# A change to a kernel

A Trainium2 kernel in Tile for eight cores. Each change is traced through the code before it is run; then its result is given, and at the end why.

## The inputs

From the reference program:

~~~python
kernel_name = 'mk_sandwich_d1_jaxref_r8_ff4196'
~~~

The reference program's inputs, by name, type and shape, before any split over the cores:

~~~text
L0_attn_x: bfloat16 [16, 512, 128]
L0_attn_Wq: bfloat16 [128, 128]
L0_attn_Wk: bfloat16 [128, 128]
L0_attn_Wv: bfloat16 [128, 128]
L0_attn_Wo: bfloat16 [128, 128]
L0_attn_W_down_kv: bfloat16 [128, 32]
L0_attn_W_up_k: bfloat16 [32, 128]
L0_attn_W_up_v: bfloat16 [32, 128]
L0_ffn_wq: bfloat16 [128, 128]
L0_ffn_wk: bfloat16 [128, 128]
L0_ffn_wv: bfloat16 [128, 128]
L0_ffn_wo: bfloat16 [128, 128]
L0_ffn_w_router: bfloat16 [128, 8]
L0_ffn_wg: bfloat16 [8, 128, 384]
L0_ffn_wu: bfloat16 [8, 128, 384]
L0_ffn_wd: bfloat16 [8, 384, 128]
L0_ffn_g1: bfloat16 [128]
L0_ffn_g2: bfloat16 [128]
~~~

## The kernel

This version passes the check below.

~~~python
import numpy as np
from concourse import mybir
F32 = mybir.dt.float32
BF16 = mybir.dt.bfloat16
F16 = mybir.dt.float16
ALU = mybir.AluOpType
ACTF = mybir.ActivationFunctionType
AX = mybir.AxisListType
P = "L0_attn_"
Q = "L0_ffn_"
def input_shard_spec():
    return {"L0_attn_x": (("core_a", "core_b", "hbm"), None, None)}
def _tables():
    t = np.arange(512, dtype=np.float64) - 256.0
    ep = np.broadcast_to(np.exp(1e-4 * t), (128, 512))
    em = np.broadcast_to(np.exp(-1e-4 * t), (128, 512))
    k = np.arange(128)[:, None]
    q = np.arange(128)[None, :]
    cfix = np.minimum(1.0, np.exp(-2e-4 * (k - q)))
    p = np.arange(128)
    mask = ((p[:, None] % 32) // 8 == np.arange(4)[None, :]).astype(np.float64)
    ones = (p % 32 == 8).astype(np.float64)[:, None]
    first = np.concatenate([ep, em, cfix, mask, ones], axis=1).astype(np.float32)
    inv = 1.0 / 10000.0 ** (np.arange(0, 8, 2, dtype=np.float32) / 8)
    ang = np.arange(512, dtype=np.float32)[None, :] * inv[p % 4][:, None]
    rope = np.concatenate([np.cos(ang), np.sin(ang)], axis=1).astype(np.float32)
    sel = np.zeros((128, 4, 128), np.float16)
    pat = np.zeros((128, 4, 128), np.float16)
    for i in range(4):
        for j in range(4):
            for d in range(8):
                sel[32 * i + 8 * j + d, j, 32 * i + d] = 1.0
                pat[32 * i + 8 * j + d, j, 32 * i + 8] = -0.35
    half = np.concatenate([np.eye(128, dtype=np.float16), sel.reshape(128, 512), pat.reshape(128, 512)], axis=1)
    return np.ascontiguousarray(first), np.ascontiguousarray(rope), np.ascontiguousarray(half)
def kernel(tc, ins, outs):
    nc = tc.nc
    V, G, A, T = nc.vector, nc.gpsimd, nc.scalar, nc.tensor
    out = outs[0]
    first_np, rope_np, half_np = _tables()
    d_first = nc.inline_tensor(first_np, name="tab_first")
    d_rope = nc.inline_tensor(rope_np, name="tab_rope")
    d_half = nc.inline_tensor(half_np, name="tab_half")
    from contextlib import ExitStack
    with ExitStack() as es:
        cp = es.enter_context(tc.sbuf_pool(name="const", bufs=1))
        wp = es.enter_context(tc.sbuf_pool(name="work", bufs=2))
        pp = es.enter_context(tc.psum_pool(name="psum", bufs=1))
        def ct(shape, dt, name):
            return cp.tile(shape, dt, name=name, tag=name)
        def wt(shape, dt, tag, bufs=2):
            return wp.tile(shape, dt, name=tag, tag=tag, bufs=bufs)
        def ps(tag, shape, dt=F32, bufs=1):
            return pp.tile(shape, dt, name=tag, tag=tag, bufs=bufs)
        xt = ct([128, 8, 128], BF16, "xt")
        xin = ins[P + "x"]
        for b in range(2):
            for h in range(2):
                eng = nc.sync if h == 0 else nc.scalar
                eng.dma_start(
                    out=xt[:, 4 * b + 2 * h : 4 * b + 2 * h + 2, :],
                    in_=xin[b, 256 * h : 256 * h + 256, :].rearrange("(c p) d -> p c d", p=128),
                )
        tab16 = ct([128, 1152], F16, "tab16")
        G.dma_start(out=tab16[:], in_=d_half[:, :])
        ident = tab16[:, 0:128]
        wk = ct([128, 128], BF16, "wk")
        wv = ct([128, 128], BF16, "wv")
        wdn = ct([128, 32], BF16, "wdn")
        wq = ct([128, 128], BF16, "wq")
        wuk = ct([32, 128], BF16, "wuk")
        wuv = ct([32, 128], BF16, "wuv")
        for t, n in ((wk, "Wk"), (wv, "Wv"), (wdn, "W_down_kv"), (wq, "Wq"), (wuk, "W_up_k"), (wuv, "W_up_v")):
            nc.sync.dma_start(out=t[:], in_=ins[P + n][:, :])
        tab32 = ct([128, 1157], F32, "tab32")
        nc.scalar.dma_start(out=tab32[:], in_=d_first[:, :])
        Ep, Em = tab32[:, 0:512], tab32[:, 512:1024]
        cfix = tab32[:, 1024:1152]
        kmask = tab32[:, 1152:1156]
        onesr = tab32[:, 1156:1157]
        wo1 = ct([128, 128], BF16, "wo1")
        wo2 = ct([128, 128], BF16, "wo2")
        for t, n in ((wo1, P + "Wo"), (wo2, Q + "wo")):
            src = ins[n][:, :].rearrange("(i j d) n -> j i d n", i=4, j=4)
            for j in range(4):
                nc.sync.dma_start(out=t[32 * j : 32 * j + 32, :], in_=src[j])
        rope = ct([128, 1024], F32, "rope")
        nc.sync.dma_start(out=rope[:], in_=d_rope[:, :])
        cosT, sinT = rope[:, 0:512], rope[:, 512:1024]
        w2 = {}
        for n in ("wq", "wk", "wv"):
            w2[n] = ct([128, 128], BF16, "w2" + n)
            nc.sync.dma_start(out=w2[n][:], in_=ins[Q + n][:, :])
        gg = ct([128, 2], BF16, "gg")
        nc.sync.dma_start(out=gg[:, 0:1], in_=ins[Q + "g1"][:].rearrange("(p o) -> p o", o=1))
        nc.sync.dma_start(out=gg[:, 1:2], in_=ins[Q + "g2"][:].rearrange("(p o) -> p o", o=1))
        wr = ct([128, 8], BF16, "wr")
        nc.sync.dma_start(out=wr[:], in_=ins[Q + "w_router"][:, :])
        wg = ct([128, 8, 384], BF16, "wg")
        wu = ct([128, 8, 384], BF16, "wu")
        wd = ct([128, 8, 3, 128], BF16, "wd")
        nc.sync.dma_start(out=wg[:], in_=ins[Q + "wg"][:, :, :].rearrange("x d h -> d x h"))
        nc.sync.dma_start(out=wu[:], in_=ins[Q + "wu"][:, :, :].rearrange("x d h -> d x h"))
        for hc in range(3):
            nc.sync.dma_start(
                out=wd[:, :, hc, :], in_=ins[Q + "wd"][:, 128 * hc : 128 * hc + 128, :].rearrange("x p d -> p x d")
            )
        nhalf = ct([128, 8], F32, "nhalf")
        G.memset(nhalf[:], -0.5)
        wuvp = ct([32, 4, 4, 8], BF16, "wuvp")
        G.tensor_copy(out=wuvp[:], in_=wuv[:].rearrange("p (i j d) -> p j i d", i=4, j=4))
        wvp = ct([128, 4, 4, 8], BF16, "wvp")
        G.tensor_copy(out=wvp[:], in_=w2["wv"][:].rearrange("p (i j d) -> p j i d", i=4, j=4))
        rot = {}
        for n in ("wq", "wk"):
            rot[n] = ct([128, 16, 8], BF16, "rot" + n)
            src = w2[n][:].rearrange("p (h e) -> p h e", e=8)
            G.tensor_scalar(rot[n][:, :, 0:4], src[:, :, 4:8], -1.0, None, ALU.mult)
            G.tensor_copy(out=rot[n][:, :, 4:8], in_=src[:, :, 0:4])
        gf = ct([128, 2], F32, "gf")
        G.tensor_copy(out=gf[:], in_=gg[:])
        identb = ct([128, 128], BF16, "identb")
        V.tensor_copy(out=identb[:], in_=ident)
        wkv = ct([128, 128], F16, "wkv")
        wkvT = ct([128, 128], F16, "wkvT")
        V.tensor_tensor(wkv[:], wk[:], wv[:], ALU.add)
        pt = ps("mm", [128, 512], F16, 2)
        T.transpose(pt[:, 0:128], wkv[:], ident)
        V.tensor_copy(out=wkvT[:], in_=pt[:, 0:128])
        acomp = ct([128, 32], F16, "acomp")
        pm = ps("mm", [128, 512], F32, 2)
        T.matmul(pm[:, 0:32], wkvT[:], wdn[:], start=True, stop=True)
        V.tensor_copy(out=acomp[:], in_=pm[:, 0:32])
        recall = ct([128, 2, 2, 64], F32, "recall")
        def ln_stats(mv, srcs, tag):
            for c, s in enumerate(srcs):
                st = wt([128, 6], F32, "st", 4)
                V.bn_stats(st[:], s)
                V.bn_aggr(mv[:, c, :], st[:])
        def power(dst, src, n):
            G.tensor_tensor(dst, src, nhalf[:, 0:n], ALU.pow)
        x1 = ct([128, 8, 128], F32, "x1")
        yv = ct([128, 8, 128], F32, "yv")
        hv = ct([128, 8, 128], F32, "hv")
        res = ct([128, 8, 128], BF16, "res")
        SC1 = 1.0 / (float(np.sqrt(np.float32(128.0))) + 1e-8)
        SC2 = float(8 ** -0.5)
        def transpose_to(dst, src, n, scale=None):
            pt = ps("mm", [128, 512], F16, 2)
            for c in range(n):
                T.transpose(pt[:, 128 * c : 128 * c + 128], src[:, c, :], ident)
            if scale is None:
                V.tensor_copy(out=dst, in_=pt[:, 0 : 128 * n])
            else:
                V.tensor_scalar(dst, pt[:, 0 : 128 * n], scale, None, ALU.mult)
        ynTs = {}
        def layer1(b):
            xb = xt[:, 4 * b : 4 * b + 4, :]
            mv = wt([128, 4, 2], F32, "mv")
            ln_stats(mv, [xb[:, c, :] for c in range(4)], "a")
            ve = wt([128, 4], F32, "ve")
            G.tensor_scalar(ve[:], mv[:, :, 1], 1e-5, None, ALU.add)
            r = wt([128, 4], F32, "r")
            power(r[:], ve[:], 4)
            xn = wt([128, 4, 128], F16, "xn")
            for c in range(4):
                V.tensor_scalar(xn[:, c, :], xb[:, c, :], mv[:, c, 0:1], r[:, c : c + 1], ALU.subtract, ALU.mult)
            xnT = wt([128, 512], F16, "xnT")
            transpose_to(xnT[:], xn, 4)
            pl = ps("mm", [128, 512], F32, 2)
            T.matmul(pl[0:32, :], acomp[:], xnT[:], start=True, stop=True)
            latT = wt([32, 512], F16, "latT")
            V.tensor_copy(out=latT[:], in_=pl[0:32, :])
            pk = ps("mm", [128, 512], F32, 2)
            T.matmul(pk[:], wuk[:], latT[:], start=True, stop=True)
            kk = []
            for s, e in enumerate((Ep, Em)):
                kc = wt([128, 512], F16, "kc")
                V.tensor_tensor(kc[:], pk[:], e, ALU.mult)
                km = wt([128, 4, 512], F16, "km%d" % s)
                for j in range(4):
                    V.tensor_scalar(km[:, j, :], kc[:], kmask[:, j : j + 1], None, ALU.mult)
                kk.append(km)
            pq = ps("mm", [128, 512], F32, 2)
            T.matmul(pq[:], wq[:], xnT[:], start=True, stop=True)
            qq = []
            for s, e in enumerate((Em, Ep)):
                qs = wt([128, 512], F16, "qs%d" % s)
                V.tensor_tensor(qs[:], pq[:], e, ALU.mult)
                qq.append(qs)
            pv_ = ps("mm", [128, 512], F32, 2)
            for c in range(4):
                T.matmul(pv_[:, 128 * c : 128 * c + 128], latT[:, 128 * c : 128 * c + 128], wuvp[:].rearrange("p a b c -> p (a b c)"), start=True, stop=True)
            v1 = wt([128, 4, 16, 9], F16, "v1")
            G.memset(v1[:, :, :, 8:9], 1.0)
            V.tensor_copy(out=v1[:].rearrange("p c s e -> p (c s) e")[:, :, 0:8], in_=pv_[:].rearrange("p (a e) -> p a e", e=8))
            o1 = wt([128, 4, 128], F16, "o")
            for hh in range(2):
                pv = ps("pv", [128, 4, 8, 9], F32, 1)
                started = False
                for jj in range(2):
                    j = 2 * hh + jj
                    for c in range(4):
                        for ip in range(2):
                            sc = ps("sc", [128, 2, 512], F32, 2)
                            for u in range(2):
                                i = 2 * ip + u
                                rows = slice(32 * i, 32 * i + 32)
                                kc_ = slice(128 * c, 128 * c + 128)
                                T.matmul(sc[:, u, 128 * c : 512], kk[0][rows, j, kc_], qq[0][rows, 128 * c : 512], start=True, stop=True)
                                if c:
                                    T.matmul(sc[:, u, 0 : 128 * c], kk[1][rows, j, kc_], qq[1][rows, 0 : 128 * c], start=True, stop=True)
                            dg = sc[:, :, 128 * c : 128 * c + 128]
                            V.tensor_tensor(dg, dg, cfix.unsqueeze(1).to_broadcast([128, 2, 128]), ALU.mult)
                            pr = wt([128, 2, 512], BF16, "pr", 4)
                            A.activation(pr[:], sc[:], ACTF.Exp, scale=SC1)
                            for u in range(2):
                                i = 2 * ip + u
                                for qc in range(4):
                                    T.matmul(
                                        pv[:, qc, jj * 4 + i, :], pr[:, u, 128 * qc : 128 * qc + 128], v1[:, c, j * 4 + i, :],
                                        start=not started, stop=(c == 3), skip_group_check=True,
                                    )
                                    started = True
                rc = recall[:, 0, b, 32 * hh : 32 * hh + 32].rearrange("p (q s) -> p q s", q=4)
                V.reciprocal(rc, pv[:, :, :, 8])
                V.tensor_tensor(
                    o1[:].rearrange("p c (h s e) -> p c h s e", h=2, e=8)[:, :, hh],
                    pv[:, :, :, 0:8], rc.unsqueeze(3).to_broadcast([128, 4, 8, 8]), ALU.mult,
                )
            oT = wt([128, 512], F16, "oT")
            transpose_to(oT[:], o1, 4)
            pa = ps("mm", [128, 512], F32, 2)
            for c in range(4):
                T.matmul(pa[:, 128 * c : 128 * c + 128], oT[:, 128 * c : 128 * c + 128], wo1[:], start=True, stop=True)
            mv = wt([128, 4, 2], F32, "mv")
            ln_stats(mv, [pa[:, 128 * c : 128 * c + 128] for c in range(4)], "b")
            ve = wt([128, 4], F32, "ve")
            G.tensor_scalar(ve[:], mv[:, :, 1], 1e-5, None, ALU.add)
            r = wt([128, 4], F32, "r")
            power(r[:], ve[:], 4)
            t1 = wt([128, 4, 128], F32, "t1")
            for c in range(4):
                V.tensor_scalar(t1[:, c, :], pa[:, 128 * c : 128 * c + 128], mv[:, c, 0:1], r[:, c : c + 1], ALU.subtract, ALU.mult)
            x1b = x1[:, 4 * b : 4 * b + 4, :]
            V.tensor_tensor(x1b, t1[:], xb, ALU.add)
            mv2 = wt([128, 4, 2], F32, "mv2")
            ln_stats(mv2, [x1b[:, c, :] for c in range(4)], "c")
            ve2 = wt([128, 2, 4], F32, "ve2")
            G.tensor_scalar(ve2[:, 0, :], mv2[:, :, 1], 1e-5, None, ALU.add)
            G.tensor_scalar(ve2[:, 1, :], mv2[:, :, 1], 1.0 + 1e-6, 1e-11, ALU.mult, ALU.add)
            r2 = wt([128, 2, 4], F32, "r2")
            power(r2[:].rearrange("p a b -> p (a b)"), ve2[:].rearrange("p a b -> p (a b)"), 8)
            yn = wt([128, 4, 128], F16, "yn")
            for c in range(4):
                V.tensor_scalar(yn[:, c, :], x1b[:, c, :], mv2[:, c, 0:1], r2[:, 1, c : c + 1], ALU.subtract, ALU.mult)
                G.tensor_scalar(yv[:, 4 * b + c, :], x1b[:, c, :], mv2[:, c, 0:1], r2[:, 0, c : c + 1], ALU.subtract, ALU.mult)
            ynT = wt([128, 512], F16, "ynT")
            transpose_to(ynT[:], yn, 4, gf[:, 0:1])
            ynTs[b] = ynT
        hnTs = {}
        def layer2(b):
            ynT = ynTs[b]
            rp = {}
            for n in ("wk", "wq"):
                pa = ps("mm", [128, 512], F32, 2)
                T.matmul(pa[:], w2[n][:], ynT[:], start=True, stop=True)
                ta = wt([128, 512], F32, "ta")
                V.tensor_tensor(ta[:], pa[:], cosT, ALU.mult)
                pb = ps("mm", [128, 512], F32, 2)
                T.matmul(pb[:], rot[n][:].rearrange("p a b -> p (a b)"), ynT[:], start=True, stop=True)
                tb = wt([128, 512], F32, "tb")
                V.tensor_tensor(tb[:], pb[:], sinT, ALU.mult)
                z = wt([128, 512], F16, "rp" + n)
                V.tensor_tensor(z[:], ta[:], tb[:], ALU.add)
                rp[n] = z
            kmx = wt([128, 1], F32, "kmx")
            V.tensor_reduce(kmx[:], rp["wk"][:], AX.X, ALU.max, apply_absolute_value=True)
            mst = wt([128, 512], F16, "mst")
            V.tensor_scalar(mst[:], tab16[:, 640:1152], kmx[:, 0:1], None, ALU.mult)
            qab = wt([128, 512], F16, "qab")
            V.scalar_tensor_tensor(qab[:], rp["wq"][:], -1.0, rp["wq"][:], ALU.mult, ALU.max)
            kx = wt([128, 4, 512], F16, "kx")
            qx = wt([128, 4, 512], F16, "qx")
            for j in range(4):
                sel = tab16[:, 128 + 128 * j : 256 + 128 * j]
                pe_ = ps("mm", [128, 512], F32, 2)
                T.matmul(pe_[:], sel, rp["wk"][:], start=True, stop=True)
                V.tensor_scalar(kx[:, j, :], pe_[:], onesr, None, ALU.add)
                pe_ = ps("mm", [128, 512], F32, 2)
                T.matmul(pe_[:], sel, rp["wq"][:], start=True, stop=False)
                T.matmul(pe_[:], mst[:, 128 * j : 128 * j + 128], qab[:], start=False, stop=True)
                V.tensor_copy(out=qx[:, j, :], in_=pe_[:])
            pv_ = ps("mm", [128, 512], F32, 2)
            for c in range(4):
                T.matmul(pv_[:, 128 * c : 128 * c + 128], ynT[:, 128 * c : 128 * c + 128], wvp[:].rearrange("p a b c -> p (a b c)"), start=True, stop=True)
            v2 = wt([128, 4, 16, 9], F16, "v1")
            G.memset(v2[:, :, :, 8:9], 1.0)
            V.tensor_copy(out=v2[:].rearrange("p c s e -> p (c s) e")[:, :, 0:8], in_=pv_[:].rearrange("p (a e) -> p a e", e=8))
            hnT = wt([128, 512], F16, "hnT")
            hnTs[b] = hnT
            for qh in range(2):
                q0 = 256 * qh
                banks = []
                for c in range(2 * qh + 1):
                    banks.append([(c, 0, 0, 256), (c, 1, 256, 256)])
                    banks.append([(c, 2, 0, 256), (c, 3, 256, 256)])
                cl = 2 * qh + 1
                banks.append([(cl, j, 128 * j, 128) for j in range(4)])
                pv = ps("pv", [128, 2, 16, 9], F32, 1)
                started = False
                for bk in banks:
                    for ip in range(2):
                        sc = ps("sc", [128, 2, 512], F32, 2)
                        for u in range(2):
                            i = 2 * ip + u
                            rows = slice(32 * i, 32 * i + 32)
                            for c, j, off, w in bk:
                                qs = q0 + 256 - w
                                T.matmul(sc[:, u, off : off + w], kx[rows, j, 128 * c : 128 * c + 128], qx[rows, j, qs : qs + w], start=True, stop=True)
                        pr = wt([128, 2, 512], BF16, "pr", 4)
                        A.activation(pr[:], sc[:], ACTF.Exp, scale=SC2)
                        c0, _, _, w0 = bk[0]
                        n = len(bk)
                        if c0 >= 2 * qh:
                            dv = pr[:].rearrange("p u (n w) -> p u n w", n=n)[:, :, :, 0:128]
                            G.affine_select(
                                out=dv, in_=dv, pattern=[[0, 2], [0, n], [1, 128]], compare_op=ALU.is_ge, fill=0.0, base=0, channel_multiplier=-1
                            )
                        for u in range(2):
                            i = 2 * ip + u
                            for c, j, off, w in bk:
                                for qi in range(2):
                                    if qi < 2 - w // 128:
                                        continue
                                    o = off + 128 * (qi - (2 - w // 128))
                                    T.matmul(
                                        pv[:, qi, j * 4 + i, :], pr[:, u, o : o + 128], v2[:, c, j * 4 + i, :],
                                        start=not started, stop=(c == 2 * qh + qi), skip_group_check=True,
                                    )
                                    started = True
                rc = recall[:, 1, b, 32 * qh : 32 * qh + 32].rearrange("p (q s) -> p q s", q=2)
                V.reciprocal(rc, pv[:, :, :, 8])
                o2 = wt([128, 2, 128], F16, "o2")
                V.tensor_tensor(
                    o2[:].rearrange("p c (s e) -> p c s e", e=8),
                    pv[:, :, :, 0:8], rc.unsqueeze(3).to_broadcast([128, 2, 16, 8]), ALU.mult,
                )
                oT = wt([128, 256], F16, "o2T")
                transpose_to(oT[:], o2, 2)
                pa = ps("mm", [128, 512], F32, 2)
                for c in range(2):
                    T.matmul(pa[:, 128 * c : 128 * c + 128], oT[:, 128 * c : 128 * c + 128], wo2[:], start=True, stop=True)
                ch = 4 * b + 2 * qh
                hb = hv[:, ch : ch + 2, :]
                V.tensor_tensor(hb, pa[:, 0:256].rearrange("p (c d) -> p c d", d=128), yv[:, ch : ch + 2, :], ALU.add)
                mv = wt([128, 2, 2], F32, "mvh")
                ln_stats(mv, [hb[:, c, :] for c in range(2)], "d")
                ms = wt([128, 2], F32, "ms")
                V.tensor_tensor(ms[:], mv[:, :, 0], mv[:, :, 0], ALU.mult)
                V.scalar_tensor_tensor(ms[:], ms[:], 1e-6, mv[:, :, 1], ALU.add, ALU.add)
                rr = wt([128, 2], F32, "rr")
                power(rr[:], ms[:], 2)
                hn = wt([128, 2, 128], F16, "hn")
                for c in range(2):
                    V.tensor_scalar(hn[:, c, :], hb[:, c, :], rr[:, c : c + 1], None, ALU.mult)
                transpose_to(hnT[:, q0 : q0 + 256], hn, 2, gf[:, 1:2])
        def moe(b):
            hnT = hnTs[b]
            pl = ps("mm", [128, 512], F32, 2)
            for c in range(4):
                T.matmul(pl[:, 8 * c : 8 * c + 8], hnT[:, 128 * c : 128 * c + 128], wr[:], start=True, stop=True)
            lg = wt([128, 4, 8], F32, "lg")
            V.tensor_copy(out=lg[:], in_=pl[:, 0:32].rearrange("p (c x) -> p c x", x=8))
            m1 = wt([128, 4], F32, "m1")
            V.tensor_reduce(m1[:], lg[:], AX.X, ALU.max)
            m1b = m1[:].unsqueeze(2).to_broadcast([128, 4, 8])
            ld = wt([128, 4, 8], F32, "ld")
            V.tensor_tensor(ld[:], lg[:], m1b, ALU.subtract)
            eq = wt([128, 4, 8], F32, "eq")
            V.tensor_scalar(eq[:], ld[:], 0.0, -1e30, ALU.is_ge, ALU.mult)
            V.tensor_tensor(eq[:], eq[:], ld[:], ALU.add)
            m2 = wt([128, 4], F32, "m2")
            V.tensor_reduce(m2[:], eq[:], AX.X, ALU.max)
            sl = wt([128, 4, 8], F32, "sl")
            V.tensor_tensor(sl[:], ld[:], m2[:].unsqueeze(2).to_broadcast([128, 4, 8]), ALU.is_ge)
            ex = wt([128, 4, 8], F32, "ex")
            A.activation(ex[:], ld[:], ACTF.Exp)
            V.tensor_tensor(ex[:], ex[:], sl[:], ALU.mult)
            sm = wt([128, 4], F32, "sm")
            V.tensor_reduce(sm[:], ex[:], AX.X, ALU.add)
            V.reciprocal(sm[:], sm[:])
            cb = wt([128, 4, 8], F16, "cb")
            V.tensor_tensor(cb[:], ex[:], sm[:].unsqueeze(2).to_broadcast([128, 4, 8]), ALU.mult)
            acc = ps("acc", [128, 4, 128], F32, 1)
            for x in range(8):
                pc = ps("mm", [128, 512], F32, 2)
                for c in range(4):
                    T.matmul(pc[:, 128 * c : 128 * c + 128], cb[:, c, x : x + 1].to_broadcast([128, 128]), ident, start=True, stop=True)
                xs = wt([128, 512], F16, "xs")
                V.tensor_tensor(xs[:], hnT[:], pc[:], ALU.mult)
                for hc in range(3):
                    hs = slice(128 * hc, 128 * hc + 128)
                    gu = ps("sc", [128, 2, 512], F32, 2)
                    T.matmul(gu[:, 0, :], wg[:, x, hs], hnT[:], start=True, stop=True)
                    T.matmul(gu[:, 1, :], wu[:, x, hs], xs[:], start=True, stop=True)
                    sg = wt([128, 512], F16, "sg", 3)
                    A.activation(sg[:], gu[:, 0, :], ACTF.Silu)
                    hh = wt([128, 512], F16, "hh", 3)
                    V.tensor_tensor(hh[:], sg[:], gu[:, 1, :], ALU.mult)
                    for c in range(4):
                        T.matmul(
                            acc[:, c, :], hh[:, 128 * c : 128 * c + 128], wd[:, x, hc, :],
                            start=(x == 0 and hc == 0 and c == 0), stop=(x == 7 and hc == 2), skip_group_check=True,
                        )
            hb = hv[:, 4 * b : 4 * b + 4, :]
            f = wt([128, 4, 128], F32, "f")
            V.tensor_tensor(f[:], acc[:], hb, ALU.add)
            mv = wt([128, 4, 2], F32, "mv")
            ln_stats(mv, [f[:, c, :] for c in range(4)], "e")
            ve = wt([128, 4], F32, "ve")
            G.tensor_scalar(ve[:], mv[:, :, 1], 1e-5, None, ALU.add)
            r = wt([128, 4], F32, "r")
            power(r[:], ve[:], 4)
            for c in range(4):
                V.tensor_scalar(f[:, c, :], f[:, c, :], mv[:, c, 0:1], r[:, c : c + 1], ALU.subtract, ALU.mult)
            V.tensor_tensor(res[:, 4 * b : 4 * b + 4, :], f[:], x1[:, 4 * b : 4 * b + 4, :], ALU.add)
        layer1(0)
        layer1(1)
        layer2(0)
        layer2(1)
        moe(0)
        moe(1)
        every = ct([128, 8, 1024], BF16, "every")
        with tc.collective(replica_groups=[list(range(8))], shared_outs=[every[:]], sems=1) as cc:
            (recv,) = cc.sems
            cc.remote_dma_broadcast_einops(every[:], res[:].rearrange("p c d -> p (c d)"), remote_sem=recv, repeat="R p f -> S p R f")
            cc.wait_inc(recv, 16, acquire=[every[:]])
        ov = out[:, :, :].rearrange("(r b) (c p) d -> p r b c d", b=2, p=128)
        ev = every[:].rearrange("p r (b c d) -> p r b c d", b=2, d=128)
        for r in range(8):
            eng = nc.sync if r % 2 == 0 else nc.scalar
            eng.dma_start(out=ov[:, r].rearrange("p b c d -> p (b c) d") if False else ov[:, r], in_=ev[:, r])
~~~

## The check

Each version is built for the chip and then run in the instruction-level simulator with its race detector on. The run must end, and the outputs must be finite and agree with the reference within bounds. A version can fail by a data race, a semaphore race, a deadlock, NaN or inf, wrong values, a read of memory that it has not written, or a refusal by the build. The simulator fills memory that was never written with NaN and refuses most reads of bytes that still belong to an earlier tile. Tile gives a tile its slot at its first write; tiles of one tag take their slots in the order in which the code first writes them, while other ready work may be reordered; a deadlock over slots is found when the kernel is built.

## Change 1, to the kernel above

~~~diff
--- before.py
+++ after.py
@@ -11,16 +11,13 @@
 def input_shard_spec():
     return {"L0_attn_x": (("core_a", "core_b", "hbm"), None, None)}
 def _tables():
-    t = np.arange(512, dtype=np.float64) - 256.0
-    ep = np.broadcast_to(np.exp(1e-4 * t), (128, 512))
-    em = np.broadcast_to(np.exp(-1e-4 * t), (128, 512))
     k = np.arange(128)[:, None]
     q = np.arange(128)[None, :]
     cfix = np.minimum(1.0, np.exp(-2e-4 * (k - q)))
     p = np.arange(128)
     mask = ((p[:, None] % 32) // 8 == np.arange(4)[None, :]).astype(np.float64)
     ones = (p % 32 == 8).astype(np.float64)[:, None]
-    first = np.concatenate([ep, em, cfix, mask, ones], axis=1).astype(np.float32)
+    first = np.concatenate([cfix, mask, ones], axis=1).astype(np.float32)
     inv = 1.0 / 10000.0 ** (np.arange(0, 8, 2, dtype=np.float32) / 8)
     ang = np.arange(512, dtype=np.float32)[None, :] * inv[p % 4][:, None]
     rope = np.concatenate([np.cos(ang), np.sin(ang)], axis=1).astype(np.float32)
@@ -50,34 +47,56 @@
             return cp.tile(shape, dt, name=name, tag=name)
         def wt(shape, dt, tag, bufs=2):
             return wp.tile(shape, dt, name=tag, tag=tag, bufs=bufs)
-        def ps(tag, shape, dt=F32, bufs=1):
-            return pp.tile(shape, dt, name=tag, tag=tag, bufs=bufs)
+        PSB = {"sc": 2, "dg": 2, "pv": 1, "mm": 1}
+        def ps(tag, shape, dt=F32):
+            return pp.tile(shape, dt, name=tag, tag=tag, bufs=PSB[tag])
+        nhalf = ct([128, 8], F32, "nhalf")
+        G.memset(nhalf[:], -0.5)
+        warm = ct([128, 1], F32, "warm")
+        G.tensor_tensor(warm[:], nhalf[:, 0:1], nhalf[:, 0:1], ALU.mult)
+        G.tensor_tensor(warm[:], warm[:], nhalf[:, 0:1], ALU.pow)
+        tq = ct([128, 512], F32, "tq")
+        G.iota(tq[:], pattern=[[1, 512]], base=-256, channel_multiplier=0, allow_small_or_imprecise_dtypes=True)
+        E_ = ct([128, 1024], F32, "etab")
+        Ep, Em = E_[:, 0:512], E_[:, 512:1024]
+        A.activation(Ep, tq[:], ACTF.Exp, scale=1e-4)
+        A.activation(Em, tq[:], ACTF.Exp, scale=-1e-4)
         xt = ct([128, 8, 128], BF16, "xt")
         xin = ins[P + "x"]
-        for b in range(2):
-            for h in range(2):
-                eng = nc.sync if h == 0 else nc.scalar
-                eng.dma_start(
-                    out=xt[:, 4 * b + 2 * h : 4 * b + 2 * h + 2, :],
-                    in_=xin[b, 256 * h : 256 * h + 256, :].rearrange("(c p) d -> p c d", p=128),
-                )
-        tab16 = ct([128, 1152], F16, "tab16")
-        G.dma_start(out=tab16[:], in_=d_half[:, :])
-        ident = tab16[:, 0:128]
+        def load_x(eng, b, h):
+            eng.dma_start(
+                out=xt[:, 4 * b + 2 * h : 4 * b + 2 * h + 2, :],
+                in_=xin[b, 256 * h : 256 * h + 256, :].rearrange("(c p) d -> p c d", p=128),
+            )
+        tabi = ct([128, 128], F16, "tabi")
+        ident = tabi[:]
+        tab32 = ct([128, 133], F32, "tab32")
+        tab16 = ct([128, 1024], F16, "tab16")
         wk = ct([128, 128], BF16, "wk")
         wv = ct([128, 128], BF16, "wv")
         wdn = ct([128, 32], BF16, "wdn")
         wq = ct([128, 128], BF16, "wq")
         wuk = ct([32, 128], BF16, "wuk")
         wuv = ct([32, 128], BF16, "wuv")
-        for t, n in ((wk, "Wk"), (wv, "Wv"), (wdn, "W_down_kv"), (wq, "Wq"), (wuk, "W_up_k"), (wuv, "W_up_v")):
-            nc.sync.dma_start(out=t[:], in_=ins[P + n][:, :])
-        tab32 = ct([128, 1157], F32, "tab32")
+        load_x(nc.sync, 0, 0)
+        load_x(nc.scalar, 0, 1)
+        nc.sync.dma_start(out=wk[:], in_=ins[P + "Wk"][:, :])
+        nc.scalar.dma_start(out=wv[:], in_=ins[P + "Wv"][:, :])
+        nc.gpsimd.dma_start(out=tabi[:], in_=d_half[:, 0:128])
+        nc.sync.dma_start(out=wdn[:], in_=ins[P + "W_down_kv"][:, :])
+        nc.scalar.dma_start(out=wuk[:], in_=ins[P + "W_up_k"][:, :])
+        nc.sync.dma_start(out=wq[:], in_=ins[P + "Wq"][:, :])
         nc.scalar.dma_start(out=tab32[:], in_=d_first[:, :])
-        Ep, Em = tab32[:, 0:512], tab32[:, 512:1024]
-        cfix = tab32[:, 1024:1152]
-        kmask = tab32[:, 1152:1156]
-        onesr = tab32[:, 1156:1157]
+        nc.sync.dma_start(out=wuv[:], in_=ins[P + "W_up_v"][:, :])
+        cfix = tab32[:, 0:128]
+        kmask = tab32[:, 128:132]
+        onesr = tab32[:, 132:133]
+        load_x(nc.sync, 1, 0)
+        load_x(nc.sync, 1, 1)
+        w2 = {}
+        for n in ("wq", "wk", "wv"):
+            w2[n] = ct([128, 128], BF16, "w2" + n)
+            nc.sync.dma_start(out=w2[n][:], in_=ins[Q + n][:, :])
         wo1 = ct([128, 128], BF16, "wo1")
         wo2 = ct([128, 128], BF16, "wo2")
         for t, n in ((wo1, P + "Wo"), (wo2, Q + "wo")):
@@ -87,10 +106,7 @@
         rope = ct([128, 1024], F32, "rope")
         nc.sync.dma_start(out=rope[:], in_=d_rope[:, :])
         cosT, sinT = rope[:, 0:512], rope[:, 512:1024]
-        w2 = {}
-        for n in ("wq", "wk", "wv"):
-            w2[n] = ct([128, 128], BF16, "w2" + n)
-            nc.sync.dma_start(out=w2[n][:], in_=ins[Q + n][:, :])
+        nc.sync.dma_start(out=tab16[:], in_=d_half[:, 128:1152])
         gg = ct([128, 2], BF16, "gg")
         nc.sync.dma_start(out=gg[:, 0:1], in_=ins[Q + "g1"][:].rearrange("(p o) -> p o", o=1))
         nc.sync.dma_start(out=gg[:, 1:2], in_=ins[Q + "g2"][:].rearrange("(p o) -> p o", o=1))
@@ -105,32 +121,34 @@
             nc.sync.dma_start(
                 out=wd[:, :, hc, :], in_=ins[Q + "wd"][:, 128 * hc : 128 * hc + 128, :].rearrange("x p d -> p x d")
             )
-        nhalf = ct([128, 8], F32, "nhalf")
-        G.memset(nhalf[:], -0.5)
         wuvp = ct([32, 4, 4, 8], BF16, "wuvp")
-        G.tensor_copy(out=wuvp[:], in_=wuv[:].rearrange("p (i j d) -> p j i d", i=4, j=4))
         wvp = ct([128, 4, 4, 8], BF16, "wvp")
-        G.tensor_copy(out=wvp[:], in_=w2["wv"][:].rearrange("p (i j d) -> p j i d", i=4, j=4))
         rot = {}
-        for n in ("wq", "wk"):
-            rot[n] = ct([128, 16, 8], BF16, "rot" + n)
-            src = w2[n][:].rearrange("p (h e) -> p h e", e=8)
-            G.tensor_scalar(rot[n][:, :, 0:4], src[:, :, 4:8], -1.0, None, ALU.mult)
-            G.tensor_copy(out=rot[n][:, :, 4:8], in_=src[:, :, 0:4])
         gf = ct([128, 2], F32, "gf")
-        G.tensor_copy(out=gf[:], in_=gg[:])
-        identb = ct([128, 128], BF16, "identb")
-        V.tensor_copy(out=identb[:], in_=ident)
-        wkv = ct([128, 128], F16, "wkv")
-        wkvT = ct([128, 128], F16, "wkvT")
-        V.tensor_tensor(wkv[:], wk[:], wv[:], ALU.add)
-        pt = ps("mm", [128, 512], F16, 2)
-        T.transpose(pt[:, 0:128], wkv[:], ident)
-        V.tensor_copy(out=wkvT[:], in_=pt[:, 0:128])
         acomp = ct([128, 32], F16, "acomp")
-        pm = ps("mm", [128, 512], F32, 2)
-        T.matmul(pm[:, 0:32], wkvT[:], wdn[:], start=True, stop=True)
-        V.tensor_copy(out=acomp[:], in_=pm[:, 0:32])
+        v1s = {}
+        for b in range(2):
+            v1s[b] = ct([128, 4, 16, 9], F16, "v1%d" % b)
+            G.memset(v1s[b][:, :, :, 8:9], 1.0)
+        def prep_first():
+            wkv = ct([128, 128], F16, "wkv")
+            wkvT = ct([128, 128], F16, "wkvT")
+            V.tensor_tensor(wkv[:], wk[:], wv[:], ALU.add)
+            pt = ps("mm", [128, 512], F16)
+            T.transpose(pt[:, 0:128], wkv[:], ident)
+            A.copy(wkvT[:], pt[:, 0:128])
+            pm = ps("dg", [128, 512], F32)
+            T.matmul(pm[:, 0:32], wkvT[:], wdn[:], start=True, stop=True)
+            A.copy(acomp[:], pm[:, 0:32])
+            G.tensor_copy(out=wuvp[:], in_=wuv[:].rearrange("p (i j d) -> p j i d", i=4, j=4))
+        def prep_second():
+            G.tensor_copy(out=wvp[:], in_=w2["wv"][:].rearrange("p (i j d) -> p j i d", i=4, j=4))
+            for n in ("wq", "wk"):
+                rot[n] = ct([128, 16, 8], BF16, "rot" + n)
+                src = w2[n][:].rearrange("p (h e) -> p h e", e=8)
+                G.tensor_scalar(rot[n][:, :, 0:4], src[:, :, 4:8], -1.0, None, ALU.mult)
+                G.tensor_copy(out=rot[n][:, :, 4:8], in_=src[:, :, 0:4])
+            G.tensor_copy(out=gf[:], in_=gg[:])
         recall = ct([128, 2, 2, 64], F32, "recall")
         def ln_stats(mv, srcs, tag):
             for c, s in enumerate(srcs):
@@ -145,92 +163,127 @@
         res = ct([128, 8, 128], BF16, "res")
         SC1 = 1.0 / (float(np.sqrt(np.float32(128.0))) + 1e-8)
         SC2 = float(8 ** -0.5)
-        def transpose_to(dst, src, n, scale=None):
-            pt = ps("mm", [128, 512], F16, 2)
+        def transpose_to(dst, src, n, scale=None, tag="mm", act=False):
+            pt = ps(tag, [128, 512], F16)
             for c in range(n):
                 T.transpose(pt[:, 128 * c : 128 * c + 128], src[:, c, :], ident)
-            if scale is None:
+            if act:
+                A.activation(dst, pt[:, 0 : 128 * n], ACTF.Copy, scale=1.0 if scale is None else scale)
+            elif scale is None:
                 V.tensor_copy(out=dst, in_=pt[:, 0 : 128 * n])
             else:
                 V.tensor_scalar(dst, pt[:, 0 : 128 * n], scale, None, ALU.mult)
         ynTs = {}
-        def layer1(b):
+        L1 = {}
+        def pre1(b):
+            first = b == 0
             xb = xt[:, 4 * b : 4 * b + 4, :]
             mv = wt([128, 4, 2], F32, "mv")
             ln_stats(mv, [xb[:, c, :] for c in range(4)], "a")
             ve = wt([128, 4], F32, "ve")
-            G.tensor_scalar(ve[:], mv[:, :, 1], 1e-5, None, ALU.add)
+            V.tensor_scalar(ve[:], mv[:, :, 1], 1e-5, None, ALU.add)
             r = wt([128, 4], F32, "r")
             power(r[:], ve[:], 4)
             xn = wt([128, 4, 128], F16, "xn")
             for c in range(4):
-                V.tensor_scalar(xn[:, c, :], xb[:, c, :], mv[:, c, 0:1], r[:, c : c + 1], ALU.subtract, ALU.mult)
+                eng = V if first else G
+                eng.tensor_scalar(xn[:, c, :], xb[:, c, :], mv[:, c, 0:1], r[:, c : c + 1], ALU.subtract, ALU.mult)
+            if first:
+                prep_first()
             xnT = wt([128, 512], F16, "xnT")
-            transpose_to(xnT[:], xn, 4)
-            pl = ps("mm", [128, 512], F32, 2)
+            transpose_to(xnT[:], xn, 4, tag="mm")
+            pl = ps("sc" if first else "mm", [128, 512], F32)
             T.matmul(pl[0:32, :], acomp[:], xnT[:], start=True, stop=True)
             latT = wt([32, 512], F16, "latT")
-            V.tensor_copy(out=latT[:], in_=pl[0:32, :])
-            pk = ps("mm", [128, 512], F32, 2)
+            if first:
+                A.copy(latT[:], pl[0:32, :])
+            else:
+                V.tensor_copy(out=latT[:], in_=pl[0:32, :])
+            qq = [wt([128, 512], F16, "qs0"), wt([128, 512], F16, "qs1")]
+            kms = [wt([128, 4, 512], F16, "km0"), wt([128, 4, 512], F16, "km1")]
+            pq = ps("sc" if first else "mm", [128, 512], F32)
+            T.matmul(pq[:], wq[:], xnT[:], start=True, stop=True)
+            V.tensor_tensor(qq[0][:], pq[:], Em, ALU.mult)
+            pk = ps("dg" if first else "mm", [128, 512], F32)
             T.matmul(pk[:], wuk[:], latT[:], start=True, stop=True)
-            kk = []
-            for s, e in enumerate((Ep, Em)):
-                kc = wt([128, 512], F16, "kc")
-                V.tensor_tensor(kc[:], pk[:], e, ALU.mult)
-                km = wt([128, 4, 512], F16, "km%d" % s)
-                for j in range(4):
-                    V.tensor_scalar(km[:, j, :], kc[:], kmask[:, j : j + 1], None, ALU.mult)
-                kk.append(km)
-            pq = ps("mm", [128, 512], F32, 2)
-            T.matmul(pq[:], wq[:], xnT[:], start=True, stop=True)
-            qq = []
-            for s, e in enumerate((Em, Ep)):
-                qs = wt([128, 512], F16, "qs%d" % s)
-                V.tensor_tensor(qs[:], pq[:], e, ALU.mult)
-                qq.append(qs)
-            pv_ = ps("mm", [128, 512], F32, 2)
+            kc0 = wt([128, 512], F16, "kc0")
+            V.tensor_tensor(kc0[:], pk[:], Ep, ALU.mult)
+            kc1 = wt([128, 512], F16, "kc1")
+            meng = V if first else G
+            meng.tensor_scalar(kms[0][:, 0, :], kc0[:], kmask[:, 0:1], None, ALU.mult)
+            V.tensor_tensor(kc1[:], pk[:], Em, ALU.mult)
+            meng.tensor_scalar(kms[1][:, 0, :], kc1[:], kmask[:, 0:1], None, ALU.mult)
+            V.tensor_tensor(qq[1][:], pq[:], Ep, ALU.mult)
+            pv_ = ps("mm", [128, 512], F32)
             for c in range(4):
                 T.matmul(pv_[:, 128 * c : 128 * c + 128], latT[:, 128 * c : 128 * c + 128], wuvp[:].rearrange("p a b c -> p (a b c)"), start=True, stop=True)
-            v1 = wt([128, 4, 16, 9], F16, "v1")
-            G.memset(v1[:, :, :, 8:9], 1.0)
+            v1 = v1s[b]
             V.tensor_copy(out=v1[:].rearrange("p c s e -> p (c s) e")[:, :, 0:8], in_=pv_[:].rearrange("p (a e) -> p a e", e=8))
+            for j in range(1, 4):
+                for s, kc in ((0, kc0), (1, kc1)):
+                    G.tensor_scalar(kms[s][:, j, :], kc[:], kmask[:, j : j + 1], None, ALU.mult)
             o1 = wt([128, 4, 128], F16, "o")
-            for hh in range(2):
-                pv = ps("pv", [128, 4, 8, 9], F32, 1)
-                started = False
-                for jj in range(2):
-                    j = 2 * hh + jj
-                    for c in range(4):
-                        for ip in range(2):
-                            sc = ps("sc", [128, 2, 512], F32, 2)
-                            for u in range(2):
-                                i = 2 * ip + u
-                                rows = slice(32 * i, 32 * i + 32)
-                                kc_ = slice(128 * c, 128 * c + 128)
-                                T.matmul(sc[:, u, 128 * c : 512], kk[0][rows, j, kc_], qq[0][rows, 128 * c : 512], start=True, stop=True)
-                                if c:
-                                    T.matmul(sc[:, u, 0 : 128 * c], kk[1][rows, j, kc_], qq[1][rows, 0 : 128 * c], start=True, stop=True)
-                            dg = sc[:, :, 128 * c : 128 * c + 128]
-                            V.tensor_tensor(dg, dg, cfix.unsqueeze(1).to_broadcast([128, 2, 128]), ALU.mult)
-                            pr = wt([128, 2, 512], BF16, "pr", 4)
-                            A.activation(pr[:], sc[:], ACTF.Exp, scale=SC1)
-                            for u in range(2):
-                                i = 2 * ip + u
-                                for qc in range(4):
-                                    T.matmul(
-                                        pv[:, qc, jj * 4 + i, :], pr[:, u, 128 * qc : 128 * qc + 128], v1[:, c, j * 4 + i, :],
-                                        start=not started, stop=(c == 3), skip_group_check=True,
-                                    )
-                                    started = True
+            L1[b] = dict(kk=kms, qq=qq, v1=v1, o1=o1)
+        OFF = [[(0, 128, 384), (1, 0, 128)], [(1, 256, 256), (2, 0, 256)], [(2, 384, 128), (3, 0, 384)]]
+        def attn1(b, j):
+            d = L1[b]
+            kk, qq, v1, o1 = d["kk"], d["qq"], d["v1"], d["o1"]
+            hh, jj = j // 2, j % 2
+            if jj == 0:
+                d["pv"] = ps("pv", [128, 4, 8, 9], F32)
+                d["n"] = 0
+            pv = d["pv"]
+            def pvmm(src, qc, c, i):
+                T.matmul(pv[:, qc, jj * 4 + i, :], src, v1[:, c, j * 4 + i, :], start=(d["n"] == 0), stop=(d["n"] >= 96), skip_group_check=True)
+                d["n"] += 1
+            dgs = wt([128, 4, 512], F32, "dgs", 2)
+            for i in range(4):
+                rows = slice(32 * i, 32 * i + 32)
+                dg = ps("dg", [128, 512], F32)
+                for c in range(4):
+                    cs = slice(128 * c, 128 * c + 128)
+                    T.matmul(dg[:, cs], kk[0][rows, j, cs], qq[0][rows, cs], start=True, stop=True)
+                V.tensor_tensor(
+                    dgs[:, i, :].rearrange("p (c q) -> p c q", q=128), dg[:].rearrange("p (c q) -> p c q", q=128),
+                    cfix.unsqueeze(1).to_broadcast([128, 4, 128]), ALU.mult,
+                )
+            for bk in range(3):
+                for ip in range(2):
+                    sc = ps("sc", [128, 2, 512], F32)
+                    for u in range(2):
+                        i = 2 * ip + u
+                        rows = slice(32 * i, 32 * i + 32)
+                        off = 0
+                        for c, qs, w in OFF[bk]:
+                            s = 0 if qs > 128 * c else 1
+                            T.matmul(sc[:, u, off : off + w], kk[s][rows, j, 128 * c : 128 * c + 128], qq[s][rows, qs : qs + w], start=True, stop=True)
+                            off += w
+                    pr = wt([128, 2, 512], BF16, "pr", 4)
+                    A.activation(pr[:], sc[:], ACTF.Exp, scale=SC1)
+                    for u in range(2):
+                        off = 0
+                        for c, qs, w in OFF[bk]:
+                            for k in range(w // 128):
+                                pvmm(pr[:, u, off : off + 128], qs // 128 + k, c, 2 * ip + u)
+                                off += 128
+            prd = wt([128, 4, 512], BF16, "prd", 2)
+            A.activation(prd[:], dgs[:], ACTF.Exp, scale=SC1)
+            for i in range(4):
+                for c in range(4):
+                    pvmm(prd[:, i, 128 * c : 128 * c + 128], c, c, i)
+            if jj == 1:
                 rc = recall[:, 0, b, 32 * hh : 32 * hh + 32].rearrange("p (q s) -> p q s", q=4)
                 V.reciprocal(rc, pv[:, :, :, 8])
                 V.tensor_tensor(
                     o1[:].rearrange("p c (h s e) -> p c h s e", h=2, e=8)[:, :, hh],
                     pv[:, :, :, 0:8], rc.unsqueeze(3).to_broadcast([128, 4, 8, 8]), ALU.mult,
                 )
+        def post1(b):
+            xb = xt[:, 4 * b : 4 * b + 4, :]
+            o1 = L1[b]["o1"]
             oT = wt([128, 512], F16, "oT")
             transpose_to(oT[:], o1, 4)
-            pa = ps("mm", [128, 512], F32, 2)
+            pa = ps("mm", [128, 512], F32)
             for c in range(4):
                 T.matmul(pa[:, 128 * c : 128 * c + 128], oT[:, 128 * c : 128 * c + 128], wo1[:], start=True, stop=True)
             mv = wt([128, 4, 2], F32, "mv")
@@ -259,15 +312,16 @@
             transpose_to(ynT[:], yn, 4, gf[:, 0:1])
             ynTs[b] = ynT
         hnTs = {}
-        def layer2(b):
+        L2 = {}
+        def pre2(b):
             ynT = ynTs[b]
             rp = {}
             for n in ("wk", "wq"):
-                pa = ps("mm", [128, 512], F32, 2)
+                pa = ps("mm", [128, 512], F32)
                 T.matmul(pa[:], w2[n][:], ynT[:], start=True, stop=True)
                 ta = wt([128, 512], F32, "ta")
                 V.tensor_tensor(ta[:], pa[:], cosT, ALU.mult)
-                pb = ps("mm", [128, 512], F32, 2)
+                pb = ps("mm", [128, 512], F32)
                 T.matmul(pb[:], rot[n][:].rearrange("p a b -> p (a b)"), ynT[:], start=True, stop=True)
                 tb = wt([128, 512], F32, "tb")
                 V.tensor_tensor(tb[:], pb[:], sinT, ALU.mult)
@@ -277,29 +331,32 @@
             kmx = wt([128, 1], F32, "kmx")
             V.tensor_reduce(kmx[:], rp["wk"][:], AX.X, ALU.max, apply_absolute_value=True)
             mst = wt([128, 512], F16, "mst")
-            V.tensor_scalar(mst[:], tab16[:, 640:1152], kmx[:, 0:1], None, ALU.mult)
+            V.tensor_scalar(mst[:], tab16[:, 512:1024], kmx[:, 0:1], None, ALU.mult)
             qab = wt([128, 512], F16, "qab")
             V.scalar_tensor_tensor(qab[:], rp["wq"][:], -1.0, rp["wq"][:], ALU.mult, ALU.max)
             kx = wt([128, 4, 512], F16, "kx")
             qx = wt([128, 4, 512], F16, "qx")
             for j in range(4):
-                sel = tab16[:, 128 + 128 * j : 256 + 128 * j]
-                pe_ = ps("mm", [128, 512], F32, 2)
+                sel = tab16[:, 128 * j : 128 * j + 128]
+                pe_ = ps("mm", [128, 512], F32)
                 T.matmul(pe_[:], sel, rp["wk"][:], start=True, stop=True)
                 V.tensor_scalar(kx[:, j, :], pe_[:], onesr, None, ALU.add)
-                pe_ = ps("mm", [128, 512], F32, 2)
+                pe_ = ps("mm", [128, 512], F32)
                 T.matmul(pe_[:], sel, rp["wq"][:], start=True, stop=False)
                 T.matmul(pe_[:], mst[:, 128 * j : 128 * j + 128], qab[:], start=False, stop=True)
                 V.tensor_copy(out=qx[:, j, :], in_=pe_[:])
-            pv_ = ps("mm", [128, 512], F32, 2)
+            pv_ = ps("mm", [128, 512], F32)
             for c in range(4):
                 T.matmul(pv_[:, 128 * c : 128 * c + 128], ynT[:, 128 * c : 128 * c + 128], wvp[:].rearrange("p a b c -> p (a b c)"), start=True, stop=True)
-            v2 = wt([128, 4, 16, 9], F16, "v1")
+            v2 = wt([128, 4, 16, 9], F16, "v2")
             G.memset(v2[:, :, :, 8:9], 1.0)
             V.tensor_copy(out=v2[:].rearrange("p c s e -> p (c s) e")[:, :, 0:8], in_=pv_[:].rearrange("p (a e) -> p a e", e=8))
-            hnT = wt([128, 512], F16, "hnT")
-            hnTs[b] = hnT
-            for qh in range(2):
+            hnTs[b] = wt([128, 512], F16, "hnT")
+            L2[b] = dict(kx=kx, qx=qx, v2=v2)
+        def attn2(b, qh):
+            kx, qx, v2 = L2[b]["kx"], L2[b]["qx"], L2[b]["v2"]
+            hnT = hnTs[b]
+            if True:
                 q0 = 256 * qh
                 banks = []
                 for c in range(2 * qh + 1):
@@ -307,11 +364,11 @@
                     banks.append([(c, 2, 0, 256), (c, 3, 256, 256)])
                 cl = 2 * qh + 1
                 banks.append([(cl, j, 128 * j, 128) for j in range(4)])
-                pv = ps("pv", [128, 2, 16, 9], F32, 1)
+                pv = ps("pv", [128, 2, 16, 9], F32)
                 started = False
                 for bk in banks:
                     for ip in range(2):
-                        sc = ps("sc", [128, 2, 512], F32, 2)
+                        sc = ps("sc", [128, 2, 512], F32)
                         for u in range(2):
                             i = 2 * ip + u
                             rows = slice(32 * i, 32 * i + 32)
@@ -348,7 +405,7 @@
                 )
                 oT = wt([128, 256], F16, "o2T")
                 transpose_to(oT[:], o2, 2)
-                pa = ps("mm", [128, 512], F32, 2)
+                pa = ps("mm", [128, 512], F32)
                 for c in range(2):
                     T.matmul(pa[:, 128 * c : 128 * c + 128], oT[:, 128 * c : 128 * c + 128], wo2[:], start=True, stop=True)
                 ch = 4 * b + 2 * qh
@@ -367,7 +424,7 @@
                 transpose_to(hnT[:, q0 : q0 + 256], hn, 2, gf[:, 1:2])
         def moe(b):
             hnT = hnTs[b]
-            pl = ps("mm", [128, 512], F32, 2)
+            pl = ps("mm", [128, 512], F32)
             for c in range(4):
                 T.matmul(pl[:, 8 * c : 8 * c + 8], hnT[:, 128 * c : 128 * c + 128], wr[:], start=True, stop=True)
             lg = wt([128, 4, 8], F32, "lg")
@@ -392,16 +449,16 @@
             V.reciprocal(sm[:], sm[:])
             cb = wt([128, 4, 8], F16, "cb")
             V.tensor_tensor(cb[:], ex[:], sm[:].unsqueeze(2).to_broadcast([128, 4, 8]), ALU.mult)
-            acc = ps("acc", [128, 4, 128], F32, 1)
+            acc = ps("pv", [128, 4, 128], F32)
             for x in range(8):
-                pc = ps("mm", [128, 512], F32, 2)
+                pc = ps("mm", [128, 512], F32)
                 for c in range(4):
                     T.matmul(pc[:, 128 * c : 128 * c + 128], cb[:, c, x : x + 1].to_broadcast([128, 128]), ident, start=True, stop=True)
                 xs = wt([128, 512], F16, "xs")
                 V.tensor_tensor(xs[:], hnT[:], pc[:], ALU.mult)
                 for hc in range(3):
                     hs = slice(128 * hc, 128 * hc + 128)
-                    gu = ps("sc", [128, 2, 512], F32, 2)
+                    gu = ps("sc", [128, 2, 512], F32)
                     T.matmul(gu[:, 0, :], wg[:, x, hs], hnT[:], start=True, stop=True)
                     T.matmul(gu[:, 1, :], wu[:, x, hs], xs[:], start=True, stop=True)
                     sg = wt([128, 512], F16, "sg", 3)
@@ -425,10 +482,23 @@
             for c in range(4):
                 V.tensor_scalar(f[:, c, :], f[:, c, :], mv[:, c, 0:1], r[:, c : c + 1], ALU.subtract, ALU.mult)
             V.tensor_tensor(res[:, 4 * b : 4 * b + 4, :], f[:], x1[:, 4 * b : 4 * b + 4, :], ALU.add)
-        layer1(0)
-        layer1(1)
-        layer2(0)
-        layer2(1)
+        pre1(0)
+        attn1(0, 0)
+        pre1(1)
+        prep_second()
+        for j in range(1, 4):
+            attn1(0, j)
+        attn1(1, 0)
+        post1(0)
+        pre2(0)
+        for j in range(1, 4):
+            attn1(1, j)
+        attn2(0, 0)
+        post1(1)
+        pre2(1)
+        attn2(0, 1)
+        attn2(1, 0)
+        attn2(1, 1)
         moe(0)
         moe(1)
         every = ct([128, 8, 1024], BF16, "every")
~~~

### Trace

1. Hunks in diff order.
 - `_tables`: `ep` and `em` leave `first`, so the table is 128+4+1 = 133 columns.
 - `ps` takes its buffer count from `PSB`. `nhalf` moves up. `warm`, `tq`, `etab` are new.
 - The loads are reordered. `tab16` splits into `tabi` (128) and `tab16` (1024).
 - Weight preparation moves into `prep_first` and `prep_second`. `v1s` becomes constant tiles.
 - `layer1` becomes `pre1`, `attn1`, `post1`. Diagonal blocks go through tag `dg`, then SBUF `dgs` and `prd`.
 - `layer2` becomes `pre2`, `attn2`. The MoE accumulator moves to tag `pv`.
 - The call order at the end is interleaved.

2. PSUM space. `sc` is [128,2,512] F32 = 4096 B = 2 banks, times 2 = 4. `dg` is 1 bank times 2 = 2. `pv` is at most 2048 B (`[128, 4, 128]` F32; the attention tile is 4·8·9·4 = 1152 B): 1 bank. `mm` is 1. The sum is 8 banks, exactly the eight the Trainium skill gives in its PSUM page. Tag `acc` has no remaining user. Does any call still pass a fourth argument to `ps`? Calls in `pre2`, `attn2`, `post1`, `moe` and `transpose_to` are all rewritten to three at most.

3. SBUF space. Growth includes `dgs` 2·8192 B, `prd` 2·4096 B, `etab`+`tq` 6 KiB, `v1s` 2.3 KiB. Constants come to roughly 65 KiB and work tiles to roughly 110 KiB, far from 208 KiB.

4. Tables. `G.iota(tq[:], pattern=[[1, 512]], base=-256...)` gives -256..255, the old `t`. `A.activation(Ep, tq[:], ACTF.Exp, scale=1e-4)` gives the old `ep`, and the negative scale gives `em`. ScalarE error of some hundred ULP is about 1e-5, below the F16 rounding of the products. `tab32` columns 0:128, 128:132, 132:133 match the new concatenation. `half` has ident 0:128, sel 128:640, pat 640:1152. After removing 128, sel is 0:512 and pat 512:1024, and the readers use `tab16[:, 128 * j : 128 * j + 128]` and `tab16[:, 512:1024]`. These agree. `warm` is 0.25, then 0.25^-0.5 = 2, finite and unread afterwards.

5. Writers before readers. `acomp` and `wuvp` are filled in `prep_first`, called within `pre1(0)` before `pl` and `pv_`. `wvp`, `rot`, `gf` are filled in `prep_second`, called after `pre1(1)`, before `post1(0)` reads `gf` and `pre2(0)` reads `rot`. `identb` is gone and nothing read it. `v1s[b]`: the memset writes element 8, the copy writes 0:8, so all nine are covered. `kms` plane 0 is written early, planes 1..3 in the loop over `range(1, 4)`, all before `attn1`.

6. `mm` has one slot. In `pre1(1)`, `pq` and `pk` both use `mm`, and the last read of `pq`, `V.tensor_tensor(qq[1][:], pq[:], Ep, ALU.mult)`, stands after the two reads of `pk`. Does `pk` wait for ever? `pk`'s matmul needs the slot of `pq`. That slot is freed after `qq[1]` is computed. On a strict textual VectorE order `kc0` would stand ahead of `qq[1]` and wait on `pk`: a cycle. However, the release order is made by the scheduler: `qq[1]` depends only on `pq`, `Ep` and a slot of tag `qs1`. That tag has two buffers, one for b=0 and one for b=1, so it is free. `qq[1]` is ready while `kc0` is not, and ready work may be moved ahead. No data edge joins `kc0` to `qq[1]`. The cycle therefore does not close under the stated slot rules. For b=0 `pl` and `pq` take the two `sc` slots and `pk` takes `dg`, so the issue does not arise there.

7. Other `mm` users: in `pre2`, `pa` is read into `ta` before `pb` is written, and each `pe_` is read before the next. In `post1`, `pa` is held through `t1`, whose inputs `mv` and `r` need no `mm` tile. Each frees without a later `mm` tile.

8. `pv` has one slot. `attn1(0,0)` opens it, and `pre1(1)` and `prep_second` take none. `attn1(0,1)` ends with the reciprocal and multiply. `attn1(0,2)` opens the next. `attn1(1,0)` opens after `attn1(0,3)`. `post1(0)` and `pre2(0)` take none. `attn2(0,0)` comes after `attn1(1,3)`, and the MoE `acc` after `attn2(1,1)`. No two overlap in text.

9. Off-diagonal cover. c=0 has q 128..511; c=1 has 0..127 and 256..511; c=2 has 0..255 and 384..511; c=3 has 0..383. That is all twelve off-diagonal blocks once each. The selector `s = 0 if qs > 128 * c else 1`: (0,128) gives 0, (1,0) gives 1, (1,256) gives 0, (2,0) gives 1, (2,384) gives 0, (3,0) gives 1. Set 0 carries exp(1e-4(k-q)) for later queries, set 1 the opposite, as before. Widths sum to 512 per bank: 384+128, 256+256, 128+384. Every element read by the Exp is written. `qs // 128 + k` for (2,384) gives 3; for (3,0) it gives 0,1,2. Correct.

10. Diagonal: `dg` columns 128c hold keys c against queries c. The product with `cfix` goes to `dgs`, and `prd[:, i, 128c..]` goes to `pvmm(..., c, c, i)`. VectorE has one PSUM input, `dg`, and one SBUF input, `cfix`: legal. Each `dg` tile receives only row tile i, and each `sc` bank only one i, so differing row tiles do not meet in one live bank.

11. `pv` flags. Per j: 3·2·2·4 = 48 off-diagonal plus 16 diagonal = 64; two j give n = 0..127. Only n=0 has start, clearing the bank; later first touches find bits clear and overwrite. Jj=0 columns never get stop, since n stays below 64; the PSUM page of the Trainium skill says `last_mm` has no observable effect, and the calls carry `skip_group_check=True`. n=127 does set stop. Could a `prd` matmul overtake n=0, letting its clear spoil a sum? Writes to one bank of one tile by TensorE keep queue order, and `pv` is one bank, so n=0 stays first.

12. Engine legality. GpSimd gains `xn`, `kms` and `warm` work, all SBUF operands; `wuvp` reads SBUF. The `A.copy` calls read PSUM and write SBUF. `nc.gpsimd.dma_start` of `tabi` is plain F16 to F16.

13. Weighing. The riskiest new place is the single `mm` slot shared by `pq` and `pk` in `pre1(1)`, closed by `V.tensor_tensor(qq[1][:], pq[:], Ep, ALU.mult)` needing nothing from `pk`. Second is the missing stop on half the `pv` columns, which changes no value. The forecast is that the build finds a schedule and the values agree.

Verdict before the run: it passes the check (chance of passing: 82 in 100).

### Result

The version passed the check.

## Why change 1 passed

A near version produced NaN or inf:

~~~text
concourse.bass_interp.WorkerFailure: Worker process crashed during simulation: 1 (exit code 1), 2 (exit code 1), 3 (exit code 1), 4 (exit code 1), 5 (exit code 1), 6 (exit code 1), 7 (exit code 1), 8 (exit code 1)
Worker 1 raised bass_rust.NonfiniteError: dt.float32@sc_1565_set:[[1024, 128], [1, 1024]]_acted has 1022 nonfinite elements, 0.77972412109375%
(The other workers' errors are in this exception's `raised`, and on stderr.)
~~~

From that version to this one:

~~~diff
--- before.py
+++ after.py
@@ -338,5 +338,5 @@
             qx = wt([128, 4, 512], F16, "qx")
             for j in range(4):
-                sel = tab16[:, 128 + 128 * j : 256 + 128 * j]
+                sel = tab16[:, 128 * j : 128 * j + 128]
                 pe_ = ps("mm", [128, 512], F32)
                 T.matmul(pe_[:], sel, rp["wk"][:], start=True, stop=True)
~~~

The place that could most easily have broken is the split of the half-precision table. `d_half` holds the identity in columns 0:128, sel in 128:640 and pat in 640:1152. The change loads the first 128 into `tabi` and `d_half[:, 128:1152]` into `tab16`, so every index into `tab16` must fall by 128. `sel = tab16[:, 128 * j : 128 * j + 128]` and `tab16[:, 512:1024]` for `mst` both do.

The near version differs only in that `sel` line, left at `128 + 128 * j : 256 + 128 * j`. For j = 0, 1, 2 it picks sel block j+1, while `mst` still shifts by group j. For j = 3 it picks columns 512:640, which is pat block 0. All slices stay in bounds and every column is loaded, so nothing is refused. For j = 3 the row 32i+8 of `kx` then holds 1 minus 0.35 times a sum of keys instead of 1, and for j = 0, 1, 2 the scores of group j+1 get the stabiliser of group j.

The message reports 1022 nonfinite elements of 131072 in an `sc` tile after the activation. Likely this is `A.activation(pr[:], sc[:], ACTF.Exp, scale=SC2)` overflowing in `attn2`, with the j = 3 scores the worst; the message names no j. The deciding rule, matching slice to table layout, comes from the code.

On a chip. No chip run of this version is shown, and a pass in the simulator leaves that open.

The trace in hindsight. The forecast was right. Step 4 decided it: it lists sel at 0:512 and pat at 512:1024 and checks both readers, one of which is the line that the near version breaks.

Step 3 is false. "Constants come to roughly 65 KiB and work tiles to roughly 110 KiB, far from 208 KiB": recounted, constants are 71892 B, about 70 KiB, and the work tiles 130248 B, about 127 KiB, so some 197 KiB, with about 10 KiB to spare.

Step 13 ranked the `mm` slot shared by `pq` and `pk` as riskiest, ahead of the table. Step 6 leaned on the scheduler moving `qq[1]` ahead; the build succeeding settles that doubt, and the pass settles the missing stop of step 11 in the simulator only.

To carry over. When a packed constant table is split into two tiles, recompute every slice of the remainder at its first and last index. A stale offset can stay in bounds, read loaded data of the wrong block and surface only as overflow far downstream.
